# Rescheduling of the projection, the attention windows and the attention products that follow them in the fused GAT + RGCN kernel

A Trainium2 kernel in raw Bass, reviewed for correctness before it was run.

## The reference

~~~python
import numpy as np
import jax
import jax.numpy as jnp
def _softmax(x, axis=-1):
    return jax.nn.softmax(x, axis=axis)
def _gelu(x):
    return jax.nn.gelu(x, approximate=True)
def _silu(x):
    return jax.nn.silu(x)
def _sigmoid(x):
    return jax.nn.sigmoid(x)
def _layernorm(x, axis=-1, eps=1e-05):
    m = jnp.mean(x, axis=axis, keepdims=True)
    v = jnp.var(x, axis=axis, keepdims=True)
    return (x - m) / jnp.sqrt(v + eps)
def _scatter_add(tgt, idx, src, axis=0):
    return tgt.at[idx].add(src)
def _segment_sum(src, seg, n):
    return jax.ops.segment_sum(src, seg, n)
kernel_name = 'mk_gnn_resnorm_d2_gnn_r16_efde8f'
def setup_inputs(seed: int=0):
    np.random.seed(seed)
    _w = jnp.asarray
    def _rec_inputs():
        import jax
        import jax.numpy as jnp
        _gk = jax.random.key(seed)
        x = -6.415e-05 + 1 * jax.random.normal(jax.random.fold_in(_gk, 1), (625, 1024), jnp.float32)
        src = jax.random.randint(jax.random.fold_in(_gk, 2), (20000,), 0, 625, jnp.int32)
        dst = jax.random.randint(jax.random.fold_in(_gk, 3), (20000,), 0, 625, jnp.int32)
        _o = jnp.argsort(dst, stable=True)
        src = src[_o]
        dst = dst[_o]
        edge_type_8 = jax.random.randint(jax.random.fold_in(_gk, 13), (20000,), 0, 8, jnp.int32)
        return (x, src, dst, edge_type_8)
    x, src, dst, edge_type_8 = _rec_inputs()
    def _L0_gnn_setup():
        import jax, jax.numpy as jnp
        import numpy as np
        NEG_SLOPE = 0.1
        EPS = 1e-05
        key = jax.random.key(seed)
        k1, k2, k3, k4, k5 = jax.random.split(key, 5)
        N, E, DIN, DOUT = (625, 10000, 1024, 1024)
        x = jax.random.normal(k1, (N, DIN), dtype=jnp.float32)
        W = jax.random.normal(k2, (DIN, DOUT), dtype=jnp.float32) * 0.02
        a = jax.random.normal(k3, (1, 2 * DOUT), dtype=jnp.float32) * 0.02
        src = jax.random.randint(k4, (E,), 0, N, dtype=jnp.int64)
        dst = jax.random.randint(k5, (E,), 0, N, dtype=jnp.int64)
        return {'x': x, 'W': W, 'a': a, 'src': src, 'dst': dst}
    _L0_gnn_all = _L0_gnn_setup()
    _L0_gnn_in = {k: v for k, v in _L0_gnn_all.items() if k in ('W', 'a')}
    del _L0_gnn_all
    def _L1_gnn_setup():
        import jax, jax.numpy as jnp
        import numpy as np
        N, D, R, E = (625, 1024, 8, 5000)
        def _rgcn(x, edge_index, edge_type, weight, root, bias):
            src, dst = (edge_index[0], edge_index[1])
            msgs = x[src]
            out = x @ root + bias
            n = x.shape[0]
            for r in range(weight.shape[0]):
                mask = (edge_type == r).astype(x.dtype)
                sums = jax.ops.segment_sum(msgs * mask[:, None], dst, num_segments=n)
                cnt = jax.ops.segment_sum(mask, dst, num_segments=n)
                mean = sums / jnp.maximum(cnt, 1.0)[:, None]
                out = out + mean @ weight[r]
            return out
        key = jax.random.key(seed)
        ks = jax.random.split(key, 8)
        s = 1.0 / np.sqrt(D)
        x = jax.random.normal(ks[0], (N, D), dtype=jnp.float32)
        edge_index = jax.random.randint(ks[1], (2, E), 0, N, dtype=jnp.int64)
        edge_type = jax.random.randint(ks[2], (E,), 0, R, dtype=jnp.int64)
        weight = jax.random.normal(ks[3], (R, D, D), dtype=jnp.float32) * s
        root = jax.random.normal(ks[4], (D, D), dtype=jnp.float32) * s
        bias = jnp.zeros((D,), dtype=jnp.float32)
        w_gate = jax.random.normal(ks[5], (2 * D, D), dtype=jnp.float32) * (1.0 / np.sqrt(2 * D))
        b_gate = jnp.zeros((D,), dtype=jnp.float32)
        return {'x': x, 'edge_index': edge_index, 'edge_type': edge_type, 'weight': weight, 'root': root, 'bias': bias, 'w_gate': w_gate, 'b_gate': b_gate}
    _L1_gnn_all = _L1_gnn_setup()
    _L1_gnn_in = {k: v for k, v in _L1_gnn_all.items() if k in ('weight', 'root', 'bias', 'w_gate', 'b_gate')}
    del _L1_gnn_all
    return {'x': x, 'src': src, 'dst': dst, 'edge_type_8': edge_type_8, 'L0_gnn_W': _L0_gnn_in['W'], 'L0_gnn_a': _L0_gnn_in['a'], 'L1_gnn_weight': _L1_gnn_in['weight'], 'L1_gnn_root': _L1_gnn_in['root'], 'L1_gnn_bias': _L1_gnn_in['bias'], 'L1_gnn_w_gate': _L1_gnn_in['w_gate'], 'L1_gnn_b_gate': _L1_gnn_in['b_gate']}
def reference(x, src, dst, edge_type_8, L0_gnn_W, L0_gnn_a, L1_gnn_weight, L1_gnn_root, L1_gnn_bias, L1_gnn_w_gate, L1_gnn_b_gate):
    import jax
    import jax.numpy as jnp
    def _L0_gnn_ref(x, W, a, src, dst):
        import jax, jax.numpy as jnp
        import numpy as np
        NEG_SLOPE = 0.1
        EPS = 1e-05
        N = x.shape[0]
        d = W.shape[1]
        h = x @ W
        a_l, a_r = (a[0, :d], a[0, d:])
        al = h @ a_l
        ar = h @ a_r
        e = jnp.exp(-jax.nn.leaky_relu(al[src] + ar[dst], negative_slope=NEG_SLOPE))
        rowsum = jax.ops.segment_sum(e, src, num_segments=N)
        h_prime = jax.ops.segment_sum(e[:, None] * h[dst], src, num_segments=N)
        h_prime = h_prime / (rowsum[:, None] + EPS)
        return jax.nn.elu(h_prime)
    def _L1_gnn_ref(x, edge_index, edge_type, weight, root, bias, w_gate, b_gate):
        import jax, jax.numpy as jnp
        import numpy as np
        N, D, R, E = (625, 1024, 8, 5000)
        def _rgcn(x, edge_index, edge_type, weight, root, bias):
            src, dst = (edge_index[0], edge_index[1])
            msgs = x[src]
            out = x @ root + bias
            n = x.shape[0]
            for r in range(weight.shape[0]):
                mask = (edge_type == r).astype(x.dtype)
                sums = jax.ops.segment_sum(msgs * mask[:, None], dst, num_segments=n)
                cnt = jax.ops.segment_sum(mask, dst, num_segments=n)
                mean = sums / jnp.maximum(cnt, 1.0)[:, None]
                out = out + mean @ weight[r]
            return out
        u = _rgcn(x, edge_index, edge_type, weight, root, bias)
        z = jnp.concatenate([u, x], axis=1) @ w_gate + b_gate
        h = jnp.tanh(u) * z + x * (1.0 - z)
        return h
    edge_index = jnp.stack([src, dst])
    x = _layernorm(x + _L0_gnn_ref(x, L0_gnn_W, L0_gnn_a, src, dst), axis=-1)
    x = _layernorm(x + _L1_gnn_ref(x, edge_index, edge_type_8, L1_gnn_weight, L1_gnn_root, L1_gnn_bias, L1_gnn_w_gate, L1_gnn_b_gate), axis=-1)
    return x
_drawn_inputs = setup_inputs
def setup_inputs(seed=0):
    import zlib
    import numpy as np
    out = dict(_drawn_inputs(seed))
    spreads = {'L1_gnn_bias': (0.0, 0.1), 'L1_gnn_b_gate': (0.0, 0.1)}
    factors = {}
    for name, (base, spread) in spreads.items():
        noise = np.random.default_rng([zlib.crc32(name.encode()), seed]).standard_normal(out[name].shape)
        drawn = base * np.exp(spread * noise) if base else spread * noise
        out[name] = jnp.asarray(drawn.astype(out[name].dtype))
    for name, factor in factors.items():
        out[name] = (out[name] * factor).astype(out[name].dtype)
    return out
~~~

## The kernel before

This version passed the check below.

Parts that the change does not touch are left out, as marked.

~~~python
import concourse.bass as bass
from concourse import mybir
from contextlib import ExitStack
def gat_rgcn_kernel(nc, dst_cols, src_cols, type_cols, dst_units, xT, x, weights, a, bias, b_gate, counts_dram, out):
    f32 = mybir.dt.float32
    f32r = mybir.dt.float32r
    bf16 = mybir.dt.bfloat16
    f16 = mybir.dt.float16
    i32 = mybir.dt.int32
    i16 = mybir.dt.int16
    ALU = mybir.AluOpType
    ACT = mybir.ActivationFunctionType
    X = mybir.AxisListType.X
    ds = bass.ds
    N, D = x.shape
    P = 128
    KT = D // P
    NT = -(-N // P)
    NP = NT * P
    H2 = D // 2
    R = counts_dram.shape[0]
    EPS = 1e-5
    SLOPE = 0.1
    FLT_MAX = 3.4028234e38
    TILES = dst_cols.shape[1]
    BODY = 5
    ALL_TILES = -(-TILES // BODY) * BODY
    STARTS = ALL_TILES - BODY + 1
    LOOP_END = STARTS * (ALL_TILES // BODY)
    SUB = 2
    UNITS = dst_units.shape[0]
    WIN = P // R
    WINDOWS = NP // WIN
    PER = P // WIN
    CODES = NT * R
    SPLIT = NP // 2
    NE = N + N % 2
    NCOL = [(0, 320), (320, NE - 320)]
    PART_A = H2 // P
    RING = 4
    RING_A = 3
    STEPS = R + 1
    ITEMS = 1 + 2 * KT
    GB = 3
    SUMS = 2 * KT
    def rows(t):
        return P if t < NT - 1 else N - P * (NT - 1)
    C_dram = nc.dram_tensor("C_dram", (R, NT, P, NP), f32, kind="Internal").ap()
    edges_dram = nc.dram_tensor("edges_dram", (2, NP), f32, kind="Internal").ap()
    ctx = ExitStack()
    with ctx:
        def sem(name):
            return ctx.enter_context(nc.semaphore(name))
        def sb(name, shape, dt, where=ctx):
            return where.enter_context(nc.sbuf_tensor(name, shape, dt))
# ... lines 56 to 93 left out
        h_parts = M1[:, :, :, :].rearrange("p s a b -> p s (a b)").rearrange("p s (l t n) -> p (s l) t n", l=2, t=NT)
        def h_part(low, half, t, p=P):
            return h_parts[0:p, 2 * half + low, t, :]
        with ExitStack() as early:
# ... lines 98 to 145 left out
        ps = ctx.enter_context(nc.psum_tensor("ps", [P, 8 * H2], f32))
        def bank(b, p=P, c0=0, c=H2):
            return ps[0:p, b * H2 + c0:b * H2 + c0 + c]
        def pair(b, p=P):
            return ps[0:p, 2 * b * H2:2 * (b + 1) * H2]
        def xw_bank(t):
            return t if t < NT - 1 else 7
        SUM_BANK = 7
# ... lines 154 to 242 left out
        SEG_Z = 2
        SEG_U = 4
        SEG_G = SEG_U + 2 * STEPS
        def chunk_rows(n, k):
            block = n // 2 if n < SEG_Z else STEPS + 2 if n < SEG_U else n // 2 - 1
            return block * D + k * P, (n % 2) * H2
        def used_before(n):
            return n * (KT - 1)
        def filled(n):
            return n * NT + NT
        def last_bank(t):
            return 5 + t if t < GB else t - GB
        Q = H2 // 2
        ALL = KT * NT
        AHEAD = 2
        SPREAD = 15
        WARM = 26
        def items(w):
            lo, hi = [AHEAD * NT + (KT - AHEAD) * NT * v // SPREAD for v in (w, w + 1)] if w < SPREAD else (ALL, ALL)
            return [divmod(i, NT) for i in range(lo, hi)]
        SPLIT_AT = {RING - 1: 0, RING: 2, RING + 1: 4, RING + 2: 6, RING + 3: 8}
        COPY_FROM = SPREAD - 1
        DRAINS = [(t, piece) for t in range(NT) for piece in range(3)]
        AL_W = SPREAD + len(DRAINS) // 2
        E_W, MULT_W = [], []
        for j in range(NT):
            E_W.append(max(AL_W + 2 + 2 * j, MULT_W[j - 2] + 2 if j >= 2 else 0))
            MULT_W.append(max(E_W[j] + 4, PER * j + 14))
        def hp_w(j):
            return MULT_W[j] + 3 if j < NT - 2 else WINDOWS
        TWINS = AL_W + 1
        def window_bank(w):
            return 2 if w >= TWINS and (w - TWINS) % 2 == 0 else 5
        def last_in_pair(w):
            return max([v for v in range(w) if window_bank(v) == window_bank(w)], default=-1)
        PE_ENGINE, DVE_ENGINE = mybir.EngineType.PE, mybir.EngineType.DVE
        def window_range(engine, w):
            why = "a start and a count of passes over the edge list, worked out above"
            return nc.values_load(lohi_row[0:1, w:w + 1], engines=(engine,), min_val=0, max_val=LOOP_END - 1,
                                  skip_runtime_bounds_check_because=why)
        block = ctx.enter_context(nc.Block())
        @block.sync
        def _(sp):
            def load_chunk(n, k, at=None, first=False):
                if not first:
                    sp.wait_ge(w_lo_done, 8 * n + k - RING + 1)
                r0, c0 = at or chunk_rows(n, k)
                sp.dma_start(w_raw[k % RING][:, :], weights[ds(r0, P), c0:c0 + H2]).then_inc(raw_here[k % RING], 16)
            def load_ahead(n, last=False):
                for k in range(KT):
                    if k < KT - RING:
                        load_chunk(n, k + RING)
                    elif not last:
                        load_chunk(n + 1, k + RING - KT)
            def flush(j):
                sp.wait_ge(window_copied, PER * (j + 1) + 1)
                for m in range(NT):
                    sp.dma_start(C_dram[:, m, :, j * P:(j + 1) * P].rearrange("r p n -> p r n"),
                                 Cst[j % 2][:, m, :, :].bitcast(f32)).then_inc(flushed[j], 16)
            def load_counts(i):
                sp.dma_start(C_hi[:, :, :].bitcast(f32), C_dram[ds(i, 1), :, :, :].rearrange("o m p n -> p (o m) n"))\
                  .then_inc(c_here, 16)
            for k in range(KT):
                if k < RING:
                    load_chunk(0, k, first=True)
                sp.dma_start(xT_raw[:, k, :], xT[k * P:(k + 1) * P, :]).then_inc(xT_here[k], 16)
                if k == 2:
                    sp.dma_start(units_i[:, :], dst_units).then_inc(edges_here, 16)
                    sp.dma_start(ints[:, 0, :], dst_cols).then_inc(edges_here, 16)
                    sp.dma_start(ints[:, 1, :], src_cols).then_inc(edges_here, 16)
                    sp.dma_start(ints[:, 2, :], type_cols).then_inc(edges_here, 16)
            sp.dma_start(a_bc[:, :], a[0, :].partition_broadcast(P)).then_inc(a_here, 16)
            load_ahead(0)
            load_ahead(1)
            for j in range(NT - 1):
                flush(j)
            for j in range(NT - 1):
                sp.wait_ge(flushed[j], 16 * NT)
            sp.wait_ge(turned, 2 * (NT - 1))
            for t in range(NT):
                even = P if t < NT - 1 else rows(t) // 16 * 16
                sp.dma_start(u[0:even, t, :], x[t * P:t * P + even, :]).then_inc(x_here[t], 16)
                if even < rows(t):
                    sp.dma_start(u[even:rows(t), t, :], x[t * P + even:N, :]).then_inc(x_here[t], 16)
            flush(NT - 1)
            for k in range(RING):
                load_chunk(SEG_Z, k + RING)
            sp.wait_ge(y_sq_done, NT)
            sp.wait_ge(flushed[NT - 1], 16 * NT)
# ... lines 332 to 345 left out
            def step_loads(i, odd, last):
# ... lines 347 to 355 left out
                sp.wait_ge(edges_stored, 16 * i + 16)
                sp.wait_ge(u_drained, 2 * NT * i + NT * (SEG_U + 1))
                sp.dma_start(scale[1 - odd][:, :], edges_dram[1 - odd, :].rearrange("(t p) -> p t", p=P),
                             allow_slow_non_contiguous=True).then_inc(edges_back, 16)
                if not last:
                    sp.wait_ge(g_ready, ITEMS * (i + 1))
# ... lines 362 to 386 left out
        def _(pool):
            pool.iota(iota_i[:, :], pattern=[[1, CODES], [P // 2, WIN]], base=0, channel_multiplier=0).then_inc(pool_consts, 1)
            pool.iota(part_col[:, :], pattern=[[0, 1]], base=0, channel_multiplier=1,
                      allow_small_or_imprecise_dtypes=True).then_inc(pool_consts, 1)
            pool.iota(iota_s[:, :], pattern=[[1, P]], base=0, channel_multiplier=0,
                      allow_small_or_imprecise_dtypes=True).then_inc(pool_consts, 1)
            pool.iota(iota_up[:, :, :], pattern=[[1, SUB], [SUB, UNITS]], base=1, channel_multiplier=0,
                      allow_small_or_imprecise_dtypes=True).then_inc(pool_consts, 1)
            pool.iota(iota_down[:, :, :], pattern=[[-1, SUB], [-SUB, UNITS]], base=1000, channel_multiplier=0,
                      allow_small_or_imprecise_dtypes=True).then_inc(pool_consts, 1)
            pool.iota(iota_body[:, :], pattern=[[BODY, ALL_TILES // BODY]], base=0, channel_multiplier=0,
                      allow_small_or_imprecise_dtypes=True).then_inc(pool_consts, 1)
            def split_chunk(n, k):
                pool.wait_ge(w_hi_done, 8 * n + k + 1)
                pool.tensor_tensor(w_lo[k % RING][:, :], w_raw[k % RING][:, :], w_hi[k % RING][:, :].bitcast(f32),
                                   ALU.subtract).then_inc(w_lo_done, 1)
            def last_chunk(k):
                pool.wait_ge(last_hi_done, k + 1)
                pool.tensor_tensor(last_w(1, k), last_raw[k][:, :], last_w(0, k).bitcast(f32),
                                   ALU.subtract).then_inc(last_lo_done, 1)
            def split_ahead(n, last=False):
                for k in range(KT):
                    if k < KT - RING:
                        split_chunk(n, k + RING)
                    elif not last:
                        split_chunk(n + 1, k + RING - KT)
            pool.wait_ge(window_counted, WINDOWS)
            for k in range(RING):
                split_chunk(SEG_Z, k)
# ... lines 416 to 456 left out
        def _(act):
            act.sem_inc(window_copied, 1)
            def split_chunk(n, k, first=False):
                act.wait_ge(raw_here[k % RING], 32 * n + 16 * (k // RING) + 16)
                if not first:
                    m, j = (n, k - RING) if k >= RING else (n - 1, k + KT - RING)
                    if j == KT - 1:
                        act.wait_ge(u_ready, filled(m))
                    else:
                        act.wait_ge(w_used, used_before(m) + j + 1)
                nc.scalar.copy(w_hi[k % RING][:, :], w_raw[k % RING][:, :]).then_inc(w_hi_done, 1)
            def split_ahead(n, last=False):
                for k in range(KT):
                    if k < KT - RING:
                        split_chunk(n, k + RING)
                    elif not last:
                        split_chunk(n + 1, k + RING - KT)
            for k in range(KT):
                if k < RING:
                    split_chunk(0, k, first=True)
                act.wait_ge(xT_here[k], 16)
                nc.scalar.copy(M_hi[0][:, k, 0:N], xT_raw[:, k, :]).then_inc(xT_hi_done, 1)
            for k in range(RING):
                split_chunk(0, k + RING)
            for k in range(RING - 1):
                split_chunk(1, k)
            def copy_h(half, t):
                act.wait_ge(u_ready, NT * half + t + 1)
                nc.scalar.copy(h_part(0, half, t, rows(t)), bank(xw_bank(t), rows(t))).then_inc(h_hi_done, 1)
                if half == 0:
                    nc.scalar.copy(h_raw[0:rows(t), t, :], bank(xw_bank(t), rows(t))).then_inc(u_drained, 1)
            for t in range(NT):
                copy_h(0, t)
            def copy_window(w):
                j, v = divmod(w, PER)
                act.wait_ge(window_counted, w + 1)
                if v == 0 and j >= 2:
                    act.wait_ge(flushed[j - 2], 16 * NT)
                    act.wait_ge(turned, 2 * (j - 1))
                nc.scalar.copy(Cst[j % 2][:, :, :, v * WIN:(v + 1) * WIN].rearrange("p m r d -> p (m r) d")
                               .rearrange("p (b q) d -> p b q d", b=2),
                               ps[:, window_bank(w) * H2:(window_bank(w) + 2) * H2]
                               .rearrange("p (b n) -> p b n", b=2)[:, :, 0:SPLIT]
                               .rearrange("p b (q d) -> p b q d", d=WIN)).then_inc(window_copied, 1)
            def copy_turned(j, part):
                m0, m1 = turn_blocks(part)
                act.wait_ge(turned, 2 * j + part + 1)
                if j >= RING_A:
                    act.wait_ge(att_done, j - RING_A + 1)
                nc.scalar.copy(att16[:, j % RING_A, m0 * P:m1 * P], bank(turn_bank(j, part), c=(m1 - m0) * P)).then_inc(turned_read, 1)
            def add_ar(j):
                act.wait_ge(al_copied, 1)
                if j >= 2:
                    act.wait_ge(attT_lo_done, j - 1)
                nc.scalar.activation(tmp[j % 2][:, :], al_bc[:, :], ACT.Identity, bias=alr[:, NT + j:NT + j + 1])\
                  .then_inc(sum_done, 1)
            def exp_e(j):
                act.wait_ge(leaky_done, j + 1)
                nc.scalar.activation(tmp[j % 2][:, :], tmp[j % 2][:, :], ACT.Exp, scale=-1.0).then_inc(exp_done, 1)
            def att_high(j):
                act.wait_ge(att_done, j + 1)
                nc.scalar.copy(M_hi[0][:, j, :], tmp[j % 2][:, :]).then_inc(attT_hi_done, 1)
            for w in range(WINDOWS):
                copy_window(w)
                for k in range(RING - 1, KT):
                    if w == SPLIT_AT[k]:
                        split_chunk(1, k)
                if COPY_FROM + NT <= w < COPY_FROM + NT + RING:
                    split_chunk(SEG_Z, w - COPY_FROM - NT)
                for j in range(NT - 1):
                    for part in range(2):
                        if w == PER * (j + 1) + (PART_A - 1 if part == 0 else NT - 1):
                            copy_turned(j, part)
                if COPY_FROM <= w < COPY_FROM + NT:
                    copy_h(1, w - COPY_FROM)
                if w == AL_W + 2:
                    act.wait_ge(al_ready, 1)
                    nc.scalar.copy(al_bc[:, :].rearrange("p (b n) -> p b n", b=2),
# ... lines 535 to 602 left out
            def sums_high(i, odd, half):
                for e in range(half * SUMS // 2, (half + 1) * SUMS // 2):
                    c0, cn = NCOL[e % 2]
                    act.wait_ge(g_ready, ITEMS * i + e + 2)
                    nc.scalar.copy(M_hi[1 - odd][:, e // 2, c0:c0 + cn], bank(5 + (e + 1) % GB, c=cn)).then_inc(sum_hi_done, 1)
            def step_work(i, odd):
                for half in range(2):
# ... lines 610 to 669 left out
        def _(dve):
# ... lines 671 to 694 left out
            step(v.tensor_scalar(win_edge[:, 1:2], part_col[:, :], float(WIN), float(WIN - 1), ALU.mult, ALU.add))
            def split_low(n, k):
                dve.wait_ge(w_hi_done, 8 * n + k + 1)
                v.tensor_tensor(w_lo[k % RING][:, :], w_raw[k % RING][:, :], w_hi[k % RING][:, :].bitcast(f32),
                                ALU.subtract).then_inc(w_lo_done, 1)
            def one_hots(c):
                t0, t1 = ALL_TILES * c // KT, ALL_TILES * (c + 1) // KT
                n = t1 - t0
                v.tensor_tensor(oh_s[:, t0 * P:t1 * P].rearrange("p (t a b) -> p t a b", a=P // 2, b=2),
                                iota_s[:, :].rearrange("p (a b) -> p a b", b=2).unsqueeze(1).broadcast_to([P, n, P // 2, 2]),
                                src_h[:, t0:t1, :].unsqueeze(2).broadcast_to([P, n, P // 2, 2]), ALU.is_equal).then_inc(oh_done, 1)
            def lows(k):
                dve.wait_ge(xT_hi_done, k + 1)
                v.tensor_tensor(M_lo[0][:, k, 0:N], xT_raw[:, k, :], M_hi[0][:, k, 0:N].bitcast(f32), ALU.subtract)\
                 .then_inc(xT_lo_done, 1)
                split_low(0, k)
            def unit_limits():
# ... lines 712 to 725 left out
            def window_limits():
# ... lines 727 to 734 left out
                step(v.tensor_tensor(lohi[:, 4:5], lohi[:, 3:4], lohi[:, 2:3], ALU.subtract))
                step(v.tensor_scalar(reach[:, 0, 0:ALL_TILES // BODY], iota_body[0:WINDOWS, :], lohi[:, 4:5], None, ALU.is_lt))
                step(v.tensor_reduce(lohi[:, 5:6], reach[:, 0, 0:ALL_TILES // BODY], X, ALU.add))
                step(v.tensor_scalar(lohi[:, 7:8], lohi[:, 5:6], -float(BODY), float(ALL_TILES), ALU.mult, ALU.add))
                step(v.tensor_tensor(lohi[:, 6:7], lohi[:, 2:3], lohi[:, 7:8], ALU.min))
                step(v.tensor_scalar(lohi[:, 5:6], lohi[:, 5:6], -float(STARTS), float(LOOP_END), ALU.mult, ALU.add))
                v.tensor_tensor(lohi[:, 7:8], lohi[:, 5:6], lohi[:, 6:7], ALU.add).then_inc(lohi_done, 1)
            lows(0)
            lows(1)
            lows(2)
            unit_limits()
            edge_keys()
            lows(3)
            one_hots(0)
            lows(4)
            lows(5)
            window_limits()
            one_hots(1)
            lows(6)
            one_hots(2)
            lows(7)
            one_hots(3)
            for c in range(AHEAD):
                split_low(1, c)
                one_hots(4 + c)
            dve.wait_ge(lohi_turned, 1)
            v.tensor_copy(lohi_row[:, :], ps[0:1, 6 * H2:6 * H2 + WINDOWS]).then_inc(row_done, 1)
            for c in range(4 + AHEAD, KT):
                one_hots(c)
            dve.wait_ge(row_done, 1)
            def low_h(t):
                r = slice(0, rows(t))
                dve.wait_ge(h_hi_done, t + 1)
                dve.wait_ge(u_drained, NT + t + 1)
                v.tensor_tensor(h_part(1, 0, t, rows(t)), h_raw[r, t, :], h_part(0, 0, t, rows(t)).bitcast(f32),
                                ALU.subtract).then_inc(h_lo_done, 1)
            def dot(half, lr, t, source, junk):
                r = slice(0, rows(t))
                at = (2 * half + lr) * NT + t
                v.scalar_tensor_tensor(junk[r, :], source, 1.0, a_bc[r, half * H2 + lr * D:half * H2 + lr * D + H2],
                                       ALU.mult, ALU.mult, accum_out=dots[r, at:at + 1]).then_inc(dot_done, 1)
            def drain_h(t, piece):
                r = slice(0, rows(t))
                o = bank(xw_bank(t), rows(t))
                if piece < 2:
                    dve.wait_ge(h_hi_done, NT + t + 1)
                    dve.wait_ge(dot_done, 2 * NT + 2 * t)
                    dot(1, piece, t, o, M_lo[0][:, piece, 0:H2])
                else:
                    v.tensor_tensor(h_part(1, 1, t, rows(t)), o, h_part(0, 1, t, rows(t)).bitcast(f32),
                                    ALU.subtract).then_inc(u_drained, 1)
            def leaky(j):
                dve.wait_ge(sum_done, j + 1)
# ... lines 788 to 794 left out
            def att_low(j):
                dve.wait_ge(attT_hi_done, j + 1)
                v.tensor_tensor(M_lo[0][:, j, :], tmp[j % 2][:, :], M_hi[0][:, j, :].bitcast(f32), ALU.subtract)\
                 .then_inc(attT_lo_done, 1)
            dve.wait_ge(oh_done, KT)
            turn = dve.alloc_register("dve_turn")
            dve.reg_mov(turn, 1)
            tile_at = dve.alloc_register("dve_tile_at")
            def hots(w):
                n = dve.snap(turn, min_val=1, max_val=WINDOWS * ALL_TILES)
                tile = dve.snap(tile_at, min_val=0, max_val=ALL_TILES - BODY)
                for s in range(BODY):
                    dve.wait_ge(counted[s], n)
                    v.tensor_scalar(hot[:, s * NP:(s + 1) * NP], table[:, :], float(WIN * w),
                                    key[:, ds(tile + s, 1)], ALU.add, ALU.is_equal).then_inc(built[s], 1)
                dve.reg_add(turn, turn, 1)
                dve.reg_add(tile_at, tile_at, BODY)
            for w in range(WINDOWS):
                first_pass = window_range(DVE_ENGINE, w)
                dve.reg_mod(tile_at, first_pass, STARTS)
                with dve.Fori(first_pass, LOOP_END, STARTS + BODY):
                    hots(w)
                if w < RING - 1 - AHEAD:
                    split_low(1, AHEAD + w)
                for k in range(RING - 1, KT):
                    if w == SPLIT_AT[k] + 1:
                        split_low(1, k)
                if w < NT:
                    low_h(w)
                if NT <= w < 3 * NT:
                    t, lr = divmod(w - NT, 2)
                    if w == NT:
                        dve.wait_ge(a_here, 16)
                    else:
                        dve.wait_ge(dot_done, w - NT)
                    dot(0, lr, t, h_raw[0:rows(t), t, :], h_part(1, 1, NT - 1))
                if SPREAD <= w < AL_W:
                    a, b = [len(DRAINS) * n // (AL_W - SPREAD) for n in (w - SPREAD, w - SPREAD + 1)]
                    for t, piece in DRAINS[a:b]:
                        drain_h(t, piece)
                if w == AL_W:
                    dve.wait_ge(dot_done, 4 * NT)
                    step(v.tensor_tensor(alr[:, :], dots[:, 0:2 * NT], dots[:, 2 * NT:4 * NT], ALU.add))
                    for t in range(NT):
                        d = v.tensor_scalar(diag[:, t * P:(t + 1) * P], ident, alr[:, t:t + 1], None, ALU.mult)
# ... lines 840 to 856 left out
            def add_elu(t):
                r = slice(0, rows(t))
                dve.wait_ge(x_here[t], 16 if t < NT - 1 else 32)
                dve.wait_ge(elu_exp, t + 1)
                dve.wait_ge(hp_read, t + 1)
# ... lines 862 to 883 left out
            def x1T_low(t):
                dve.wait_ge(x1T_hi_done, t + 1)
                v.tensor_tensor(M_lo[0][:, :, t * P:t * P + rows(t)],
                                pair(x1T_pair(t)).rearrange("p (k n) -> p k n", k=KT)[:, :, 0:rows(t)],
                                M_hi[0][:, :, t * P:t * P + rows(t)].bitcast(f32), ALU.subtract).then_inc(x1T_lo_done, 1)
            add_elu(0)
            add_elu(1)
# ... lines 891 to 905 left out
            for half in range(2):
                for t in range(NT):
                    r, c = slice(0, rows(t)), slice(half * H2, (half + 1) * H2)
                    dve.wait_ge(u_ready, NT * (SEG_Z + half) + t + 1)
                    v.tensor_tensor(z[r, t, c], bank(t, rows(t)), z[r, t, c], ALU.add).then_inc(u_drained, 1)
            dve.wait_ge(u_here, 16 * NT)
            def add_u(i, odd, half, t):
# ... lines 913 to 918 left out
                v.scalar_tensor_tensor(u[r, t, half * H2:(half + 1) * H2], bank(t, rows(t)), scale[odd][r, t:t + 1],
                                       u[r, t, half * H2:(half + 1) * H2], ALU.mult, ALU.add).then_inc(u_drained, 1)
            def edge_counts(i, odd):
                dve.wait_ge(g_ready, ITEMS * i + 1)
                v.tensor_scalar(edge_rows(1 - odd), bank(5, 2, c=SPLIT), 1.0, None, ALU.max).then_inc(g_drained, 1)
                dve.wait_ge(g_drained, ITEMS * (i + 1) + 1)
                dve.sem_inc(edges_read, 1)
            def sum_low(i, odd, e):
                c0, cn = NCOL[e % 2]
                dve.wait_ge(sum_hi_done, SUMS * i + e + 1)
                v.tensor_tensor(M_lo[1 - odd][:, e // 2, c0:c0 + cn], bank(5 + (e + 1) % GB, c=cn),
                                M_hi[1 - odd][:, e // 2, c0:c0 + cn].bitcast(f32), ALU.subtract).then_inc(g_drained, 1)
            def step_work(i, odd):
                for half in range(2):
# ... lines 933 to 960 left out
            def gate(t, half, from_bank):
# ... lines 962 to 965 left out
                v.scalar_tensor_tensor(u[r, t, c], xf[r, t, c], 2.0, o, ALU.mult, ALU.add,
                                       accum_out=h_sum[r, t, half:half + 1]).then_inc(u_drained, 1)
                dve.wait_ge(u_drained, NT * (SEG_G + half) + t + 1 + NT)
            quarters = stats[:, 0:2, :, :].rearrange("p a b s -> p (a b) s")
            def gate_quarter(q, from_bank, from_col):
# ... lines 971 to 1011 left out
        def _(pe):
# ... lines 1013 to 1015 left out
            def product_item(k, t, lhs_hi, lhs_lo, opens, closes_, to=None):
# ... lines 1017 to 1023 left out
                elif t == NT - 1:
                    last.then_inc(w_used, 1)
            def xw_item(half, k, t):
                if t == 0:
                    pe.wait_ge(w_lo_done, 8 * half + k + 1)
                    if half == 0:
                        pe.wait_ge(xT_lo_done, k + 1)
                if k == 0:
                    pe.wait_ge(u_drained, NT * half + t + 1)
                product_item(k, t, M_hi[0], M_lo[0], k == 0, k == KT - 1, to=xw_bank(t))
            def chunk_items(*ks):
                for k in ks:
                    for t in range(NT):
                        xw_item(0, k, t)
            pe.wait_ge(ones_set, 1)
            for _ in range(WARM):
                mm(bank(6, c=P), ones_r[:, :], ones_r[:, :], start=True, stop=True)
            chunk_items(0, 1, 2)
            pe.wait_ge(units_diag_done, 1)
            for c in range(2):
                last = mm(ps[0:WINDOWS, (4 + c) * H2:(4 + c) * H2 + SUB * UNITS], ones[0:UNITS, 0:WINDOWS],
                          unit_diag[:, c, :, :].rearrange("u s v -> u (s v)"), start=True, stop=True)
            last.then_inc(units_bcast, 1)
            chunk_items(3, 4, 5, 6)
            pe.wait_ge(lohi_done, 1)
            mm(ps[0:1, 6 * H2:6 * H2 + WINDOWS], lohi[:, 7:8], ident[0:WINDOWS, 0:WINDOWS],
               start=True, stop=True).then_inc(lohi_turned, 1)
            chunk_items(7)
            for k in range(AHEAD):
                for t in range(NT):
                    xw_item(1, k, t)
            def turn_counts(j, part, blocks=None):
                m0, m1 = turn_blocks(part)
# ... lines 1057 to 1063 left out
                if m == m1 - 1:
                    last.then_inc(turned, 1)
            def att_h(t, d, half):
                c, k = slice(t * P, t * P + rows(t)), slice(0, rows(d))
                o = bank(2 * hp_pair(t) + half, rows(t))
# ... lines 1069 to 1084 left out
            def counts(w):
                n = pe.snap(turn, min_val=1, max_val=WINDOWS * ALL_TILES)
                edge = pe.snap(edge_at, min_val=0, max_val=(ALL_TILES - BODY) * P)
                for s in range(BODY):
                    pe.wait_ge(built[s], n)
                    for c in range(2):
                        last = mm(bank(window_bank(w) + c, c=SPLIT), oh_s[:, ds(edge + s * P, P)],
                                  hot[:, s * NP + c * SPLIT:s * NP + (c + 1) * SPLIT],
                                  start=False, stop=False, skip_group_check=True)
                    last.then_inc(counted[s], 1)
                pe.reg_add(turn, turn, 1)
                pe.reg_add(edge_at, edge_at, BODY * P)
            for w in range(WINDOWS):
                first_pass = window_range(PE_ENGINE, w)
                pe.reg_mod(edge_at, first_pass, STARTS)
                pe.reg_mul(edge_at, edge_at, P)
                pe.wait_ge(window_copied, last_in_pair(w) + 2)
                if w == TWINS:
                    pe.wait_ge(u_drained, 2 * NT + 4)
                for c in range(2):
                    mm(bank(window_bank(w) + c, c=2), zeros[:, :], zeros[:, 0:2], start=True, stop=False, skip_group_check=True)
                with pe.Fori(first_pass, LOOP_END, STARTS + BODY):
                    counts(w)
                mm(bank(window_bank(w) + 1, c=2), zeros[:, :], zeros[:, 0:2], start=False, stop=True, skip_group_check=True)\
                    .then_inc(window_counted, 1)
                for k, t in items(w):
                    xw_item(1, k, t)
                for j in range(NT - 1):
                    m = w - PER * (j + 1)
                    if 0 <= m < NT:
                        turn_counts(j, 0 if m < PART_A else 1, (m,))
                if w == AL_W + 1:
                    pe.wait_ge(diag_done, 1)
                    pe.wait_ge(u_drained, 3 * NT)
                    for c in range(2):
                        last = mm(bank(c, c=SPLIT), ones, diag[:, c * SPLIT:(c + 1) * SPLIT], start=True, stop=True)
                    last.then_inc(al_ready, 1)
                for j in range(NT - 1):
                    if w == hp_w(j):
                        pe.wait_ge(attT_lo_done, j + 1)
                        pe.wait_ge(h_lo_done, NT)
                        for half in range(2):
                            att_h(0, j, half)
                    if w == hp_w(j) + 1:
                        row_sums(j)
            def turn_x1(t):
                pe.wait_ge(x1_done, t + 1)
                for k in range(KT):
                    last = nc.tensor.transpose(pair(x1T_pair(t))[:, k * P:k * P + rows(t)], u[0:rows(t), t, k * P:(k + 1) * P],
                                               ident[0:rows(t), 0:rows(t)])
                last.then_inc(x1T_ready, 1)
            E = NT - 1
            pe.wait_ge(attT_lo_done, E)
            for half in range(2):
                att_h(0, E - 1, half)
            for part in range(2):
                turn_counts(E, part)
            for d in range(E):
                for half in range(2):
                    att_h(1, d, half)
            row_sums(E - 1)
            for d in range(E):
                att_h(2, d, 1)
            pe.wait_ge(attT_lo_done, NT)
            row_sums(E)
            for t in range(NT):
                if t == 2:
                    pe.wait_ge(turned_read, 2 * E + 1)
                    for d in range(E):
                        att_h(2, d, 0)
                if t == 3:
                    pe.wait_ge(turned_read, 2 * NT)
# ... lines 1157 to 1163 left out
                if t == 3:
                    pe.wait_ge(hp_read, 2)
                    turn_x1(0)
                    turn_x1(1)
            def product(n, lhs_hi, lhs_lo, before, open_=True, close=True, sums_before=None):
                for k in range(KT):
                    pe.wait_ge(w_lo_done, 8 * n + k + 1)
                    if sums_before is not None:
                        pe.wait_ge(g_drained, sums_before + 1 + 2 * (k + 1))
                    for t in range(NT):
                        if k == 0 and open_ and before is not None:
                            pe.wait_ge(u_drained, before + t + 1)
                        product_item(k, t, lhs_hi, lhs_lo, open_ and k == 0, close and k == KT - 1)
            def z_items(k, tiles):
                pe.wait_ge(w_lo_done, 8 * SEG_Z + k + 1)
                for t in tiles:
                    product_item(k, t, M_hi[0], M_lo[0], k == 0, k == KT - 1)
            pe.wait_ge(u_drained, NT * (SEG_Z + 1))
            pe.wait_ge(x1T_lo_done, 2)
            for k in range(RING):
# ... lines 1184 to 1232 left out
            def turn_u(t, kh):
                it = kh * NT + t
                pe.wait_ge(u_drained, NT * (SEG_G - 2 + kh) + t + 1 + NT)
                if it >= GB:
                    pe.wait_ge(uT_lo_done, it - GB + 1)
# ... lines 1238 to 1244 left out
            for kh, m in ((0, 0), (1, 1)):
                n = SEG_G - 1 + kh
                for k in range(KT):
                    pe.wait_ge(w_lo_done, 8 * n + k + 1)
                    if kh == 1 and k % 4 == 0:
                        pe.wait_ge(uT_lo_done, NT + NT * (k // 4))
                    for t in range(NT):
                        if k == 0:
                            pe.wait_ge(u_drained, NT * n + t + 1)
                        product_item(k, t, M_hi[m], M_lo[m], k == 0, k == KT - 1)
                    if k < 2:
                        for t in range(GB) if k == 0 else range(GB, NT):
                            turn_u(t, kh)
            for t in range(NT):
                if t >= GB:
                    pe.wait_ge(u_drained, NT * SEG_G + t - GB + 1 + NT)
                c = slice(t * P, t * P + rows(t))
                pieces = [(0, H2)] if t < NT - 1 else [(0, Q), (Q, H2)]
                for f0, f1 in pieces:
                    if f0 > 0:
                        pe.wait_ge(u_drained, NT * SEG_G + t - GB + 2 + NT)
                    o = bank(last_bank(t) + (f0 > 0), rows(t), c=f1 - f0)
                    for k in range(KT):
# ... lines 1268 to 1273 left out
def kernel(**inputs):
# ... lines 1275 to 1304 left out
    args = [nc.dram_tensor(name, v.shape, mybir.dt.from_np(v.dtype), kind="ExternalInput").ap() for name, v in arrays.items()]
    counts = nc.dram_tensor("counts_dram", (relations, -(-n // 128), 128, 128 * -(-n // 128)), mybir.dt.int16, kind="Internal").ap()
    out = nc.dram_tensor("out", (n, d), mybir.dt.float32, kind="ExternalOutput").ap()
# ... lines 1308 to 1310 left out
~~~

## The change

The change feeds the tensor engine earlier and more evenly. Weight and xT loads are interleaved, the first two chunks run in rounds that start on the high parts alone, and five of the eight second-half chunks now run before the edge windows. With the projection finished by window 6, the attention chain starts eight windows sooner and the windows begin to alternate between two bank pairs at window 16. The alternation is anchored to the last window, so the products of node tile 1 can fill the wait for the last attention tile after the window loop.

~~~diff
--- before.py
+++ after.py
@@ -253,15 +253,15 @@
         def last_bank(t):
             return 5 + t if t < GB else t - GB
         Q = H2 // 2
         ALL = KT * NT
-        AHEAD = 2
-        SPREAD = 15
-        WARM = 26
+        AHEAD = 5
+        SPREAD = 7
+        DOTS_AHEAD = 7
+        WARM = 10
         def items(w):
             lo, hi = [AHEAD * NT + (KT - AHEAD) * NT * v // SPREAD for v in (w, w + 1)] if w < SPREAD else (ALL, ALL)
             return [divmod(i, NT) for i in range(lo, hi)]
-        SPLIT_AT = {RING - 1: 0, RING: 2, RING + 1: 4, RING + 2: 6, RING + 3: 8}
         COPY_FROM = SPREAD - 1
         DRAINS = [(t, piece) for t in range(NT) for piece in range(3)]
         AL_W = SPREAD + len(DRAINS) // 2
         E_W, MULT_W = [], []
@@ -269,11 +269,11 @@
             E_W.append(max(AL_W + 2 + 2 * j, MULT_W[j - 2] + 2 if j >= 2 else 0))
             MULT_W.append(max(E_W[j] + 4, PER * j + 14))
         def hp_w(j):
             return MULT_W[j] + 3 if j < NT - 2 else WINDOWS
-        TWINS = AL_W + 1
+        TWINS = AL_W + 2
         def window_bank(w):
-            return 2 if w >= TWINS and (w - TWINS) % 2 == 0 else 5
+            return 2 if w >= TWINS and (WINDOWS - w) % 2 == 0 else 5
         def last_in_pair(w):
             return max([v for v in range(w) if window_bank(v) == window_bank(w)], default=-1)
         PE_ENGINE, DVE_ENGINE = mybir.EngineType.PE, mybir.EngineType.DVE
         def window_range(engine, w):
@@ -302,18 +302,18 @@
             def load_counts(i):
                 sp.dma_start(C_hi[:, :, :].bitcast(f32), C_dram[ds(i, 1), :, :, :].rearrange("o m p n -> p (o m) n"))\
                   .then_inc(c_here, 16)
             for k in range(KT):
-                if k < RING:
-                    load_chunk(0, k, first=True)
+                load_chunk(0, k, first=k < RING)
                 sp.dma_start(xT_raw[:, k, :], xT[k * P:(k + 1) * P, :]).then_inc(xT_here[k], 16)
-                if k == 2:
+                if k == RING - 1:
                     sp.dma_start(units_i[:, :], dst_units).then_inc(edges_here, 16)
                     sp.dma_start(ints[:, 0, :], dst_cols).then_inc(edges_here, 16)
                     sp.dma_start(ints[:, 1, :], src_cols).then_inc(edges_here, 16)
                     sp.dma_start(ints[:, 2, :], type_cols).then_inc(edges_here, 16)
             sp.dma_start(a_bc[:, :], a[0, :].partition_broadcast(P)).then_inc(a_here, 16)
-            load_ahead(0)
+            for k in range(RING):
+                load_chunk(1, k)
             load_ahead(1)
             for j in range(NT - 1):
                 flush(j)
             for j in range(NT - 1):
@@ -471,14 +471,11 @@
                         split_chunk(n, k + RING)
                     elif not last:
                         split_chunk(n + 1, k + RING - KT)
             for k in range(KT):
-                if k < RING:
-                    split_chunk(0, k, first=True)
+                split_chunk(0, k, first=k < RING)
                 act.wait_ge(xT_here[k], 16)
                 nc.scalar.copy(M_hi[0][:, k, 0:N], xT_raw[:, k, :]).then_inc(xT_hi_done, 1)
-            for k in range(RING):
-                split_chunk(0, k + RING)
             for k in range(RING - 1):
                 split_chunk(1, k)
             def copy_h(half, t):
                 act.wait_ge(u_ready, NT * half + t + 1)
@@ -486,8 +483,10 @@
                 if half == 0:
                     nc.scalar.copy(h_raw[0:rows(t), t, :], bank(xw_bank(t), rows(t))).then_inc(u_drained, 1)
             for t in range(NT):
                 copy_h(0, t)
+            for k in range(RING - 1, KT):
+                split_chunk(1, k)
             def copy_window(w):
                 j, v = divmod(w, PER)
                 act.wait_ge(window_counted, w + 1)
                 if v == 0 and j >= 2:
@@ -517,11 +516,8 @@
                 act.wait_ge(att_done, j + 1)
                 nc.scalar.copy(M_hi[0][:, j, :], tmp[j % 2][:, :]).then_inc(attT_hi_done, 1)
             for w in range(WINDOWS):
                 copy_window(w)
-                for k in range(RING - 1, KT):
-                    if w == SPLIT_AT[k]:
-                        split_chunk(1, k)
                 if COPY_FROM + NT <= w < COPY_FROM + NT + RING:
                     split_chunk(SEG_Z, w - COPY_FROM - NT)
                 for j in range(NT - 1):
                     for part in range(2):
@@ -741,11 +737,11 @@
                 v.tensor_tensor(lohi[:, 7:8], lohi[:, 5:6], lohi[:, 6:7], ALU.add).then_inc(lohi_done, 1)
             lows(0)
             lows(1)
             lows(2)
+            lows(3)
             unit_limits()
             edge_keys()
-            lows(3)
             one_hots(0)
             lows(4)
             lows(5)
             window_limits()
@@ -755,13 +751,12 @@
             lows(7)
             one_hots(3)
             for c in range(AHEAD):
                 split_low(1, c)
-                one_hots(4 + c)
+                if 4 + c < KT:
+                    one_hots(4 + c)
             dve.wait_ge(lohi_turned, 1)
             v.tensor_copy(lohi_row[:, :], ps[0:1, 6 * H2:6 * H2 + WINDOWS]).then_inc(row_done, 1)
-            for c in range(4 + AHEAD, KT):
-                one_hots(c)
             dve.wait_ge(row_done, 1)
             def low_h(t):
                 r = slice(0, rows(t))
                 dve.wait_ge(h_hi_done, t + 1)
@@ -772,8 +767,13 @@
                 r = slice(0, rows(t))
                 at = (2 * half + lr) * NT + t
                 v.scalar_tensor_tensor(junk[r, :], source, 1.0, a_bc[r, half * H2 + lr * D:half * H2 + lr * D + H2],
                                        ALU.mult, ALU.mult, accum_out=dots[r, at:at + 1]).then_inc(dot_done, 1)
+            def dot_raw(n):
+                t, lr = divmod(n, 2)
+                if n > 0:
+                    dve.wait_ge(dot_done, n)
+                dot(0, lr, t, h_raw[0:rows(t), t, :], h_part(1, 1, NT - 1))
             def drain_h(t, piece):
                 r = slice(0, rows(t))
                 o = bank(xw_bank(t), rows(t))
                 if piece < 2:
@@ -813,22 +813,19 @@
                 first_pass = window_range(DVE_ENGINE, w)
                 dve.reg_mod(tile_at, first_pass, STARTS)
                 with dve.Fori(first_pass, LOOP_END, STARTS + BODY):
                     hots(w)
-                if w < RING - 1 - AHEAD:
-                    split_low(1, AHEAD + w)
-                for k in range(RING - 1, KT):
-                    if w == SPLIT_AT[k] + 1:
-                        split_low(1, k)
-                if w < NT:
-                    low_h(w)
-                if NT <= w < 3 * NT:
-                    t, lr = divmod(w - NT, 2)
-                    if w == NT:
-                        dve.wait_ge(a_here, 16)
-                    else:
-                        dve.wait_ge(dot_done, w - NT)
-                    dot(0, lr, t, h_raw[0:rows(t), t, :], h_part(1, 1, NT - 1))
+                if w == 0:
+                    split_low(1, AHEAD)
+                    for t in range(NT):
+                        low_h(t)
+                    split_low(1, AHEAD + 1)
+                    dve.wait_ge(a_here, 16)
+                    for n in range(DOTS_AHEAD):
+                        dot_raw(n)
+                    split_low(1, AHEAD + 2)
+                elif w <= 2 * NT - DOTS_AHEAD:
+                    dot_raw(DOTS_AHEAD + w - 1)
                 if SPREAD <= w < AL_W:
                     a, b = [len(DRAINS) * n // (AL_W - SPREAD) for n in (w - SPREAD, w - SPREAD + 1)]
                     for t, piece in DRAINS[a:b]:
                         drain_h(t, piece)
@@ -1034,18 +1031,38 @@
             def chunk_items(*ks):
                 for k in ks:
                     for t in range(NT):
                         xw_item(0, k, t)
+            def chunk_rounds(k):
+                cols = [slice(t * P, t * P + rows(t)) for t in range(NT)]
+                outs = [bank(xw_bank(t), rows(t)) for t in range(NT)]
+                pe.wait_ge(xT_hi_done, k + 1)
+                pe.wait_ge(w_hi_done, k + 1)
+                for t in range(NT):
+                    if k == 0:
+                        pe.wait_ge(u_drained, t + 1)
+                    mm(outs[t], M_hi[0][:, k, cols[t]], w_hi[k][:, :], start=k == 0, stop=False)
+                pe.wait_ge(xT_lo_done, k + 1)
+                for t in range(NT):
+                    mm(outs[t], M_lo[0][:, k, cols[t]], w_hi[k][:, :], start=False, stop=False)
+                pe.wait_ge(w_lo_done, k + 1)
+                for t in range(NT):
+                    last = mm(outs[t], M_hi[0][:, k, cols[t]], w_lo[k][:, :], start=False, stop=False)
+                last.then_inc(w_used, 1)
             pe.wait_ge(ones_set, 1)
             for _ in range(WARM):
-                mm(bank(6, c=P), ones_r[:, :], ones_r[:, :], start=True, stop=True)
-            chunk_items(0, 1, 2)
+                mm(bank(6).rearrange("p (a b) -> p a b", b=P), ones_r[:, :],
+                   ones_r[:, :].unsqueeze(1).broadcast_to([P, H2 // P, P]), start=True, stop=True)
+            chunk_rounds(0)
+            chunk_rounds(1)
+            chunk_items(2)
+            chunk_items(3)
             pe.wait_ge(units_diag_done, 1)
             for c in range(2):
                 last = mm(ps[0:WINDOWS, (4 + c) * H2:(4 + c) * H2 + SUB * UNITS], ones[0:UNITS, 0:WINDOWS],
                           unit_diag[:, c, :, :].rearrange("u s v -> u (s v)"), start=True, stop=True)
             last.then_inc(units_bcast, 1)
-            chunk_items(3, 4, 5, 6)
+            chunk_items(4, 5, 6)
             pe.wait_ge(lohi_done, 1)
             mm(ps[0:1, 6 * H2:6 * H2 + WINDOWS], lohi[:, 7:8], ident[0:WINDOWS, 0:WINDOWS],
                start=True, stop=True).then_inc(lohi_turned, 1)
             chunk_items(7)
@@ -1098,9 +1115,9 @@
                 first_pass = window_range(PE_ENGINE, w)
                 pe.reg_mod(edge_at, first_pass, STARTS)
                 pe.reg_mul(edge_at, edge_at, P)
                 pe.wait_ge(window_copied, last_in_pair(w) + 2)
-                if w == TWINS:
+                if w == TWINS + (WINDOWS - TWINS) % 2:
                     pe.wait_ge(u_drained, 2 * NT + 4)
                 for c in range(2):
                     mm(bank(window_bank(w) + c, c=2), zeros[:, :], zeros[:, 0:2], start=True, stop=False, skip_group_check=True)
                 with pe.Fori(first_pass, LOOP_END, STARTS + BODY):
@@ -1133,16 +1150,17 @@
                     last = nc.tensor.transpose(pair(x1T_pair(t))[:, k * P:k * P + rows(t)], u[0:rows(t), t, k * P:(k + 1) * P],
                                                ident[0:rows(t), 0:rows(t)])
                 last.then_inc(x1T_ready, 1)
             E = NT - 1
-            pe.wait_ge(attT_lo_done, E)
-            for half in range(2):
-                att_h(0, E - 1, half)
+            for d in range(E - 1):
+                for half in range(2):
+                    att_h(1, d, half)
             for part in range(2):
                 turn_counts(E, part)
-            for d in range(E):
+            pe.wait_ge(attT_lo_done, E)
+            for t in range(2):
                 for half in range(2):
-                    att_h(1, d, half)
+                    att_h(t, E - 1, half)
             row_sums(E - 1)
             for d in range(E):
                 att_h(2, d, 1)
             pe.wait_ge(attT_lo_done, NT)
~~~

## The check

The check is the build for the chip, then a run in the instruction-level simulator with its race detector on. The run must end, and the outputs must be finite and agree with the reference within bounds. The ways it can end:

A. it passes
B. a data race: two accesses to the same memory (SBUF, PSUM or DRAM) that nothing orders, a PSUM bank conflict among them
C. a semaphore race: a wait that different increments can meet, or an increment or clear that is not ordered with a wait and can change what the wait sees
D. deadlock or hang: instructions wait on each other for ever, whether the build finds the cycle, the simulator stops, or the run times out
E. NaN or inf turns up in an output or on the way
F. wrong values: finite, but they differ from the reference by more than the check allows
G. a read of memory that was never written or still holds another tile's data, or an access out of bounds
H. the build refuses the kernel: no space, an operand or instruction that the hardware rules do not allow, or a check of the builder such as low-precision accumulation
I. the chip stops the program with an error

## The review, before the run

Constants: KT=8, NT=5, WINDOWS=40, PER=8, RING=4, AHEAD=5, SPREAD=7. These give COPY_FROM=6, AL_W=14, TWINS=16, MULT_W=[20,22,30,38,46] and `hp_w`=23, 25, 33, 40.

**Start-up, weight ring.** SP now issues `load_chunk(0, 4..7)` between the xT loads, waiting for `w_lo_done` 1..4. DVE reaches 4 with `lows(3)`, which now stands before `unit_limits()`, so no edge data is needed first. ACT's `split_chunk(0, 4..7)` waits for `w_used` 1..4. `chunk_rounds` gives one increment for each of chunks 0 and 1, and `chunk_items(2)` and `chunk_items(3)` give the next two. PE reaches `units_diag_done` only after chunk 3, which matches DVE's order. No cycle.

**Second half.** `split_chunk(1, 4..7)` needs `w_used` 8..11, which are chunks (1,0)..(1,3). All of these run before window 0. `split_low(1, 0..4)` runs before the windows and 5..7 at w == 0. `items(w)` covers 25..40 exactly. `raw_here[0]` reaches 64 for (1,4) and 80 for (2,0), as awaited.

**One-hots and dots.** `one_hots` runs 0..7 once each, so `oh_done` reaches 8. `dot_raw` runs n=0..6 at w=0 and 7, 8, 9 at w=1..3, each after the first behind `dot_done`.

**Drains.** ACT copies half 1 in windows 6..10, and DVE drains 15 pieces in windows 7..13. `u_drained` goes 10 to 15. PE waits for 15 before the al broadcast in banks 0 and 1 at w=15, and for 14 before window 16 takes banks 2 and 3. Junk writes into `M_lo[0]` touch chunks 0 and 1, which PE has finished with.

**Warm-up.** The moving operand is a zero-step broadcast of 4×128 into one whole bank, 512 columns, which is legal. Bank 6 is next written by PE itself.

**Window banks.** From 16 on, even windows use banks 2 and 3 and odd windows use 5 and 6. The wait `pe.wait_ge(window_copied, last_in_pair(w) + 2)` protects each reuse by another window. Since `window_copied` starts at 1, the value v+2 means that window v has been copied.

**After the loop: least trusted.** Windows 38 and 39 use banks 2/3 and 5/6. Before window 39, PE waits for `last_in_pair(39) + 2` = 37 + 2 = 39, which covers copies 0..37 only. Window 38's copy is the increment that makes 40.

The first work after the loop is now `for d in range(E - 1)` with `att_h(1, d, half)`, and no wait stands before it. `hp_pair` is not shown. Banks 0 and 1 hold tile 0's product, 4 is the likely turn bank, 5 and 6 hold window 39, and 7 is `SUM_BANK`. That leaves `hp_pair(1)` = 1, banks 2 and 3, which the new parity also suggests.

Previously these products followed `turn_counts(E, part)`. That call reads `Cst`, so it must wait for the last copy (41), and this covered every window bank. Moving the products ahead of it loses the cover.

Other orderings were sought:
- No `turn_counts` or `hp_w` step falls on w=39.
- PE's remaining waits in window 39 are `built[s]` from DVE.
- DVE's last step before `hots(39)` is probably the multiplication for j=3 at w=38. It should need only ACT's work of windows up to about 36.
- `attT_lo_done` E, which would follow ACT's later work, is now awaited after the new products.

So ACT's `copy_window(38)` reads banks 2 and 3 with nothing ordering it before PE's write. In time the copy probably ends during window 39, so values may look right, but a detector of unordered accesses should object. The Trainium skill's PSUM page says that two engines on one bank and quadrant at once raise a collision, so semaphores must guard them by bank and quadrant. A wait for `window_copied` at 40 would close it.

Inputs of the moved products are ready: `attT_lo_done` 3 was awaited at w=33, and half 1 was covered by `u_drained` 15. The remaining doubt is a guard inside the unseen lines of `att_h`, which the old order did not need.

A 16%, B 74%, C 2%, D 3%, E 0.5%, F 2%, G 0.5%, H 1.5%, I 0.5%.

Forecast: B.

## The result

The version failed with a data race.

~~~text
PsumBankConflict: PSUM bank conflict (core 0): PE WRITE(ps) and the earlier Activation READ(ps) both use PSUM bank 2, partitions 0-31, and nothing orders them: the earlier instruction is Activation instruction #104 and engine PE is only synchronized with Activation instructions through #103. Two engines may not access one 2048-byte PSUM bank within the same 32-partition quadrant at the same time, reads included and whether or not their bytes overlap (here partitions 0-127 on Activation and 0-127 on PE): the bank is one single-ported RAM per partition and the hardware does not arbitrate. On trn2 the NEFF runs to completion and NRT reports TRAINIUM_NC_ERROR_TYPE_PSUM_COLLISION (NRT_EXEC_COMPLETED_WITH_ERR, code 1004), a colliding read can return corrupted data and a colliding Activation or DVE write is mostly dropped; measured for every pairing of a PE write, an Activation read or write and a DVE read or write in one block, clean across quadrants and across banks. Order the two with a semaphore wait, or put them on different banks. (neuron-cc's scheduler fences such pairs, in a pass concourse does not run; Tile serializes the accesses to each PSUM bank.)
Prior Instruction I-1221 : ACT TensorCopy wait:S[window_counted]>=39 out=[dt.float32r@Cst0_set+96:[[5120, 128], [128, 40], [1, 16]]] in=[dt.float32@ps_set+1024:[[4096, 128], [512, 2], [1, 320]]]  update:S[window_copied]++1
Current Instruction I-7968 :  PE Matmult out=[dt.float32@ps_set+1024:[[4096, 128], [1, 512]]] in=[dt.float32r@M1_set:[[10240, 128], [1, 512]], dt.float32r@M_hi0_set+128:[[5120, 128], [1, 128]]] start_tensor_calc=True stop_tensor_calc=False tile_size=(128, 128) tile_position=(0, 0) 
~~~

## The repair

A later version passed the same check. Against the failing version:

~~~diff
--- before.py
+++ after.py
@@ -1145,18 +1145,19 @@
                     if w == hp_w(j) + 1:
                         row_sums(j)
             def turn_x1(t):
                 pe.wait_ge(x1_done, t + 1)
                 for k in range(KT):
                     last = nc.tensor.transpose(pair(x1T_pair(t))[:, k * P:k * P + rows(t)], u[0:rows(t), t, k * P:(k + 1) * P],
                                                ident[0:rows(t), 0:rows(t)])
                 last.then_inc(x1T_ready, 1)
             E = NT - 1
+            pe.wait_ge(window_copied, WINDOWS)
             for d in range(E - 1):
                 for half in range(2):
                     att_h(1, d, half)
             for part in range(2):
                 turn_counts(E, part)
             pe.wait_ge(attT_lo_done, E)
             for t in range(2):
                 for half in range(2):
                     att_h(t, E - 1, half)
~~~

## Why

**The fault.** PE's first matmul group after the window loop starts on PSUM banks 2 and 3. ACT's read of those banks for window 38 is not ordered before it. The lines are `for d in range(E - 1):` with `att_h(1, d, half)`, now placed directly after `E = NT - 1` with no wait before them.

**The arithmetic.**
- AL_W is 7 + 15 // 2 = 14, so TWINS is 16.
- `(WINDOWS - w) % 2 == 0` gives even windows from 16 on banks 2 and 3. Window 38 therefore uses 2 and 3, and window 39 uses 5 and 6.
- `act.sem_inc(window_copied, 1)` starts the count at 1, so the copy of window v raises it to v + 2. Window 38's copy makes 40.
- PE's last printed wait on this semaphore before the moved products is at w = 39: `pe.wait_ge(window_copied, last_in_pair(w) + 2)` = 37 + 2 = 39. That covers copies 0 to 37.

**The message.**
- The ACT instruction waits for `window_counted` >= 39, which is w + 1, so w = 38. Its output offset 96 in `Cst0` is v * WIN = 6 * 16, which agrees. It reads from `ps` element 1024, the start of bank 2, over two banks.
- The PE matmul writes element 1024 with `start_tensor_calc=True`, and its stationary operand begins at column 128 of `M_hi0`. That is `att_h(1, 0, 0)`, so `hp_pair(1)` is 1.
- PE is ordered with ACT through #103, and the copy is #104. The printed lines do not show whether #103 is the copy of window 37 or a later step ordered through DVE.

**Why it passed before.** There the `att_h(1, …)` group came after `turn_counts(E, part)`. The last block's counts, `Cst`, are complete only after all copies, so a wait there covers window 38 too. The body holding that wait is left out; that it stands there is inferred from the earlier pass. The change moved the products ahead of it. The new bank parity takes window 39 off banks 2 and 3, but leaves window 38's copy as the read to wait for.

**The repair.** Its one line, `pe.wait_ge(window_copied, WINDOWS)`, waits for 40. In the printed code only ACT's copies raise the count after the initial increment, in order, so 40 means that the copy of window 38 has completed. This cures the fault: the increment is attached to the reading instruction itself. It does not wait for window 39's copy, which reads banks 5 and 6, so the products may still start before that copy has ended. The diff has no other line.

The interleaved loads, `chunk_rounds`, the warm-up, AHEAD and the dots stand unchanged in the version that passed.

**Not settled.** Whether the two accesses would overlap in time, and whether values would have differed, is not shown. The failing run stopped at this message.

## On a chip

The fault can do harm on a chip if ACT falls behind. By the Trainium skill's PSUM page, a PE write and an ACT read of one bank and quadrant at once are not arbitrated: the run ends with status 1004 and the read can return wrong data. By the code, a still later copy would find window 38's counts overwritten; how often the timing would allow either is not shown. PE has window 39 to get through first.

## The review in hindsight

The review was right, and the message confirms its bank, window and instruction pair. The deciding step was to count the last wait with the semaphore's initial increment included: "Before window 39, PE waits for `last_in_pair(39) + 2` = 37 + 2 = 39, which covers copies 0..37 only."

It then asked which instruction is the next to use the banks of window 38, and saw that the moved products have no wait before them. `hp_pair` was left out, and the review inferred banks 2 and 3 by excluding the others; the tool's offset 1024 bears this out. It also looked for an indirect ordering through DVE before settling, and the wait it proposed is the one in the repair.

## What to carry to other kernels

When work is moved ahead of a step that waited for something, list every buffer that the old wait covered, not only the one it was written for. With two bank pairs used in turn, the wait inside the loop protects reuse by the next window of the same pair; the first user of a pair after the loop must also be ordered after that pair's last reader, by a wait of its own or by one that already stands before it. Count that wait with the semaphore's initial value, and guard PSUM by bank and quadrant, reads included.
